# A change to a kernel

A Trainium2 kernel in Tile for eight cores. Each change is traced through the code before it is run; then its result is given, and at the end why.

## The inputs

From the reference program:

~~~python
kernel_name = 'mk_macaron_d1_jaxref_r8_aba1bb'
~~~

The reference program's inputs, by name, type and shape, before any split over the cores:

~~~text
L0_attn_x: bfloat16 [16, 256, 128]
L0_attn_w_q: bfloat16 [16, 128, 64]
L0_attn_w_k: bfloat16 [16, 128, 64]
L0_attn_w_v: bfloat16 [16, 128, 64]
L0_attn_w_o: bfloat16 [1024, 128]
L0_ffn_gate_weight: bfloat16 [8, 128]
L0_ffn_ln_gamma: bfloat16 [128]
L0_ffn_ln_beta: bfloat16 [128]
L0_ffn_wi: bfloat16 [8, 128, 512]
L0_ffn_wo: bfloat16 [8, 512, 128]
L0_ffn_conf_w1: bfloat16 [64, 128]
L0_ffn_conf_b1: bfloat16 [64]
L0_ffn_conf_w2: bfloat16 [1, 64]
L0_ffn_conf_b2: bfloat16 [1]
L0_ffn_comp_w: bfloat16 [1, 128]
L0_ffn_comp_b: bfloat16 [1]
~~~

## The kernel

This version passes the check below.

~~~python
import concourse.bass as bass
import concourse.tile as tile
from concourse import mybir
from concourse.libnrt import get_dma_mask_from_physical, logical_to_physical_core_id
from concourse.masks import make_identity
F32 = mybir.dt.float32
BF = mybir.dt.bfloat16
F16 = mybir.dt.float16
ALU = mybir.AluOpType
ACTF = mybir.ActivationFunctionType
AX = mybir.AxisListType
EPS = 1e-5
NE = 8
CAP = 256
NSLOT = 1024
LIM = 128
BIG = 16384.0
RLO, RHI = 1e-30, 1e30
I32 = mybir.dt.int32
ALL = [list(range(8))]
def input_shard_spec():
    return {"L0_attn_x": (("core_a", "core_b", "hbm"), None, None)}
def kernel(tc, ins, outs):
    nc = tc.nc
    ins = {k: v[tuple(slice(None) for _ in v.shape)] for k, v in ins.items()}
    outs = [o[tuple(slice(None) for _ in o.shape)] for o in outs]
    V, S, T, G = nc.vector, nc.scalar, nc.tensor, nc.gpsimd
    with (
        tc.sbuf_pool(name="cst", bufs=1) as cst,
        tc.sbuf_pool(name="wk", bufs=1) as wk,
        tc.sbuf_pool(name="rot", bufs=2) as rot,
        tc.psum_pool(name="pa", bufs=2) as pa,
        tc.psum_pool(name="pb", bufs=4) as pb,
        tc.manual_schedule(engines={mybir.EngineType.PE, mybir.EngineType.Activation, mybir.EngineType.DVE}),
    ):
        def psA(dtype=F32, w=1024):
            return pa.tile([128, w], dtype, name="psA", tag="psA")
        def psB(dtype=F32, w=512):
            return pb.tile([128, w], dtype, name="psB", tag="psB")
        X = wk.tile([128, 4, 128], BF, name="X")
        gw = cst.tile([10, 128], BF, name="gw")
        nc.sync.dma_start(out=X[:].rearrange("p (b r) h -> p b r h", b=2),
                          in_=ins["L0_attn_x"].rearrange("b (p r) h -> p b r h", r=2))
        nc.scalar.dma_start(out=gw[0:8, :], in_=ins["L0_ffn_gate_weight"])
        nc.scalar.dma_start(out=gw[8:9, :], in_=ins["L0_ffn_ln_gamma"].rearrange("(o h) -> o h", o=1))
        nc.sync.dma_start(out=gw[9:10, :], in_=ins["L0_ffn_ln_beta"].rearrange("(o h) -> o h", o=1))
        WI = cst.tile([128, NE, 512], BF, name="WI")
        WO = cst.tile([128, NE, 4, 128], BF, name="WO")
        nc.sync.dma_start(out=WI[:], in_=ins["L0_ffn_wi"].rearrange("e h i -> h e i"))
        nc.sync.dma_start(out=WO[:], in_=ins["L0_ffn_wo"].rearrange("e (p c) h -> p e c h", c=4))
        WQ = cst.tile([128, 16, 64], BF, name="WQ")
        WK = cst.tile([128, 16, 64], BF, name="WK")
        WV = cst.tile([128, 16, 64], BF, name="WV")
        WP = cst.tile([128, 8, 128], BF, name="WP")
        WIv = WI[:].rearrange("h e (i c) -> h e i c", c=4)
        S.preload_act_table_set("natural_log_exp_and_others")
        ones = cst.tile([128, 512], BF, name="ones")
        V.memset(ones[:], 1.0)
        nlim = cst.tile([128, 1], F32, name="nlim")
        V.memset(nlim[:], -float(LIM))
        mhalf = cst.tile([128, 2], F32, name="mhalf")
        V.memset(mhalf[:], -0.5)
        pid = V.partition_id()
        idb = cst.tile([128, 128], BF, name="idb")
        make_identity(nc, idb[:])
        tie = cst.tile([128, NE], F32, name="tie")
        G.iota(tie[:], pattern=[[1, NE]], base=0, channel_multiplier=0, allow_small_or_imprecise_dtypes=True)
        us = cst.tile([128, 128], BF, name="us")
        G.affine_select(out=us[:], in_=ones[:, 0:128], pattern=[[1, 128]], compare_op=ALU.is_gt, fill=0.0,
                        base=0, channel_multiplier=-1)
        ui = cst.tile([128, 128], BF, name="ui")
        G.affine_select(out=ui[:], in_=ones[:, 0:128], pattern=[[1, 128]], compare_op=ALU.is_ge, fill=0.0,
                        base=0, channel_multiplier=-1)
        usb = cst.tile([128, 128], BF, name="usb")
        G.affine_select(out=usb[:], in_=us[:], pattern=[[1, 128]], compare_op=ALU.not_equal, fill=-BIG,
                        base=0, channel_multiplier=-1)
        bigc = cst.tile([128, 16], BF, name="bigc")
        G.memset(bigc[:], BIG / 128)
        ec = cst.tile([128, 2, 8], BF, name="ec")
        G.iota(ec[:], pattern=[[0, 2], [1, 8]], base=0, channel_multiplier=0, allow_small_or_imprecise_dtypes=True)
        class Moe:
            pass
        def warm(n, w=512):
            p = psB()
            for _ in range(n):
                T.matmul(p[:, 0:w], ones[:, 0:128], ones[:, 0:w], start=True, stop=True)
        def m_new(x, nm):
            M = Moe()
            M.x, M.nm = x, nm
            for f in ("st", "mv", "r", "nb", "xn", "xnT", "mx", "oh", "d", "rk", "slot", "base", "pl", "pr", "cnt", "rx", "pd"):
                setattr(M, f, {})
            M.rkt = wk.tile([128, 4, 8], F32, name=nm + "rkt")
            M.gkt = wk.tile([128, 4], F32, name=nm + "gkt")
            M.dt = wk.tile([128, 4, 8], F32, name=nm + "dt")
            return M
        def tl(M, f, b, shape, dt=F32):
            if b in getattr(M, f):
                return getattr(M, f)[b]
            t = wk.tile(shape, dt, name=f"{M.nm}{f}{b}")
            getattr(M, f)[b] = t
            return t
        def m_stat(M, b, i):
            if i == 0:
                tl(M, "st", b, [128, 2, 6])
                tl(M, "mv", b, [128, 2, 2])
            V.bn_stats(out=M.st[b][:, i, :], in_=M.x[b][:, i, :])
            if i == 1:
                for k in range(2):
                    V.bn_aggr(out=M.mv[b][:, k, :], in_=M.st[b][:, k, :])
        def rsqrt(out, v, eps, nm):
            a = wk.tile([128, 2], F32, name=nm)
            G.tensor_scalar(out=a[:], in0=v, scalar1=eps, scalar2=None, op0=ALU.add)
            G.tensor_tensor(out=out, in0=a[:], in1=mhalf[:], op=ALU.pow)
        def m_rs(M, b, two=True):
            rx = tl(M, "rx", b, [128, 2])
            rsqrt(rx[:], M.mv[b][:, :, 1], EPS * EPS / (1.0 + EPS) if two else EPS, f"{M.nm}a{b}")
            if not two:
                M.r[b] = rx
        def m_r1(M, b):
            rsqrt(tl(M, "r", b, [128, 2])[:], M.mv[b][:, :, 1], EPS, f"{M.nm}a1{b}")
        def m_xn(M, b, engines):
            r, mv = M.rx[b], M.mv[b]
            xn = tl(M, "xn", b, [128, 2, 128], BF)
            if "S" in engines:
                nb = tl(M, "nb", b, [128, 2])
                V.scalar_tensor_tensor(out=nb[:], in0=mv[:, :, 0], scalar=-1.0, in1=r[:], op0=ALU.mult,
                                       op1=ALU.mult)
            for i in range(2):
                if engines[i] == "S":
                    S.activation(xn[:, i, :], M.x[b][:, i, :], ACTF.Identity, scale=r[:, i:i + 1],
                                 bias=nb[:, i:i + 1])
                else:
                    (V if engines[i] == "V" else G).tensor_scalar(
                        out=xn[:, i, :], in0=M.x[b][:, i, :], scalar1=mv[:, i, 0:1], scalar2=r[:, i:i + 1],
                        op0=ALU.subtract, op1=ALU.mult)
        def m_tr(M, b):
            pt = psB(BF, 1024)
            for i in range(2):
                T.transpose(pt[:, i * 128:(i + 1) * 128], M.xn[b][:, i, :], idb[:])
            xnT = tl(M, "xnT", b, [128, 256], BF)
            V.tensor_copy(xnT[:], pt[:, 0:256])
        def mm(o, l, rr, st=False, last=False):
            T.matmul(o, l, rr, start=st, stop=last, skip_group_check=True)
        def m_logit(M, b):
            pl = M.pl[b] = psB()
            for i, g in enumerate((bh, bl)):
                mm(pl[:, 0:16], ones[:, 0:128], g[:].rearrange("p j e -> p (j e)"), st=i == 0)
            for i in range(2):
                for g in (gh, gl):
                    mm(pl[:, 8 * i:8 * i + 8], M.xnT[b][:, i * 128:(i + 1) * 128], g[:], last=g is gl)
        def b8(t2):
            return t2.unsqueeze(2).to_broadcast([128, 2, 8])
        def be(t8):
            return t8.unsqueeze(1).to_broadcast([128, 2, 8])
        def m_top(M, b):
            L = M.pl[b][:, 0:16].rearrange("p (j e) -> p j e", j=2)
            mx = tl(M, "mx", b, [128, 2])
            V.tensor_reduce(out=mx[:], in_=L, axis=AX.X, op=ALU.max)
            oh = tl(M, "oh", b, [128, 2, 8], BF)
            V.tensor_tensor(out=oh[:], in0=L, in1=b8(mx[:]), op=ALU.is_ge)
            d = M.dt[:, 2 * b:2 * b + 2, :]
            V.tensor_tensor(out=d, in0=L, in1=b8(mx[:]), op=ALU.subtract)
            S.activation(d, d, ACTF.Exp)
        def m_rank0(M, b):
            pr = M.pr[b] = psB()
            mm(pr[:, 0:16], ones[:, 0:128], bigc[:], st=True)
            mm(pr[:, 16:32].rearrange("p (j e) -> p j e", j=2), ones[:, 0:128], ec[:])
            if b == 1:
                for q in range(2):
                    mm(pr[:, 0:32].rearrange("p (g e) -> p g e", g=4), ones[:, 0:128],
                       M.oh[0][:, q, :].unsqueeze(1).to_broadcast([128, 4, 8]))
        def m_rank(M, b):
            pr = M.pr[b]
            oh = M.oh[b]
            f = oh[:].rearrange("p j e -> p (j e)")
            both = pr[:, 0:32].rearrange("p (r j e) -> p r j e", r=2, j=2)
            mm(pr[:, 0:16], usb[:], f)
            mm(pr[:, 16:32], ui[:], f)
            mm(both[:, :, 0, :], us[:], be(oh[:, 1, :]))
            mm(both[:, :, 1, :], ui[:], be(oh[:, 0, :]), last=True)
            if b == 1:
                pc = psB()
                for q in range(4):
                    mm(pc[:, 0:8], ones[:, 0:128], M.oh[q // 2][:, q % 2, :], st=q == 0, last=q == 3)
                S.copy(tl(M, "cnt", 0, [128, 8])[:], pc[:, 0:8])
                M.over = wk.tile([128, 1], F32, name=M.nm + "ov")
                S.activation(wk.tile([128, 8], F32, name=M.nm + "oj")[:], pc[:, 0:8], ACTF.Relu, bias=nlim[:],
                             accum_out=M.over[:])
        def m_slot(M, b):
            pr = M.pr[b]
            sl = wk.tile([128, 2, 8], F32, name=f"{M.nm}sl{b}")
            V.tensor_copy(M.rkt[:, 2 * b:2 * b + 2, :], pr[:, 0:16].rearrange("p (j e) -> p j e", j=2))
            V.scalar_tensor_tensor(out=sl[:], in0=M.rkt[:, 2 * b:2 * b + 2, :], scalar=float(LIM),
                                   in1=pr[:, 16:32].rearrange("p (j e) -> p j e", j=2), op0=ALU.is_lt, op1=ALU.mult)
            V.tensor_reduce(out=tl(M, "slot", b, [128, 2])[:], in_=sl[:], axis=AX.X, op=ALU.add)
        def m_base(M, b):
            hr = wk.tile([128, 2, 2], F32, name=f"{M.nm}hr{b}")
            G.tensor_scalar(out=hr[:, 0, :], in0=M.r[b][:, 0:2], scalar1=0.5, scalar2=1.0, op0=ALU.mult, op1=ALU.add)
            G.tensor_tensor(out=hr[:, 1, :], in0=M.mv[b][:, :, 0], in1=M.r[b][:, 0:2], op=ALU.mult)
            G.tensor_scalar(out=hr[:, 1, :], in0=hr[:, 1, :], scalar1=-0.5, scalar2=None, op0=ALU.mult)
            base = tl(M, "base", b, [128, 2, 128])
            for i in range(2):
                G.tensor_scalar(out=base[:, i, :], in0=M.x[b][:, i, :], scalar1=hr[:, 0, i:i + 1],
                                scalar2=hr[:, 1, i:i + 1], op0=ALU.mult, op1=ALU.add)
        def m_dsel(M, hf, j):
            V.tensor_scalar(out=M.D[:, hf, j, :], in0=iota[:, hf * 512:(hf + 1) * 512],
                            scalar1=M.slot[j // 2][:, j % 2:j % 2 + 1], scalar2=None, op0=ALU.is_equal)
        def m_disp(M, hf, j):
            if j == 0:
                M.pd[hf] = psB()
            T.matmul(M.pd[hf][:], M.xn[j // 2][:, j % 2, :], M.D[:, hf, j, :], start=j == 0, stop=j == 3)
        def second(M):
            r2 = wk.tile([128, 4, 8], F32, name="o_r2", tag="o_r2")
            for b in range(2):
                rb = r2[:, 2 * b:2 * b + 2, :]
                V.tensor_scalar(out=rb, in0=M.rkt[:, 2 * b:2 * b + 2, :], scalar1=float(LIM - 1), scalar2=0.0, op0=ALU.subtract,
                                op1=ALU.max)
                V.tensor_tensor(out=rb, in0=rb, in1=M.oh[b][:], op=ALU.mult)
            with tc.For_i(0, NE, 1) as e:
                s2 = wk.tile([128, 4], F32, name="o_s2", tag="o_s2")
                V.tensor_copy(s2[:], r2[:, :, bass.ds(e, 1)].rearrange("p j o -> p (j o)"))
                D2 = wk.tile([128, 4, 128], BF, name="o_D2", tag="o_D2")
                p2 = psB()
                c2 = psB(BF, 1024)
                for j in range(4):
                    V.tensor_scalar(out=D2[:, j, :], in0=iota[:, 0:128], scalar1=s2[:, j:j + 1], scalar2=None,
                                    op0=ALU.is_equal)
                    T.matmul(p2[:, 0:128], M.xn[j // 2][:, j % 2, :], D2[:, j, :], start=j == 0, stop=j == 3)
                for j in range(4):
                    T.transpose(c2[:, j * 128:(j + 1) * 128], D2[:, j, :], idb[:])
                C2 = wk.tile([128, 512], BF, name="o_C2", tag="o_C2")
                V.tensor_copy(C2[:], c2[:, 0:512])
                X2 = wk.tile([128, 128], BF, name="o_X2", tag="o_X2")
                V.tensor_scalar(out=X2[:], in0=p2[:, 0:128], scalar1=gam, scalar2=bet, op0=ALU.mult, op1=ALU.add)
                wi2 = wk.tile([128, 512], BF, name="o_wi", tag="o_wi")
                V.tensor_copy(wi2[:], WI[:, bass.ds(e, 1), :].rearrange("h o i -> h (o i)"))
                wo2 = wk.tile([128, 4, 128], BF, name="o_wo", tag="o_wo")
                V.tensor_copy(wo2[:], WO[:, bass.ds(e, 1), :, :].rearrange("p o c h -> p (o c) h"))
                wi2v = wi2[:].rearrange("h (i c) -> h i c", c=4)
                h2 = psA()
                for c in range(4):
                    T.matmul(h2[:, c * 128:(c + 1) * 128], wi2v[:, :, c], X2[:], start=True, stop=True)
                H2 = wk.tile([128, 4, 128], BF, name="o_H2", tag="o_H2")
                S.activation(H2[:].rearrange("p c t -> p (c t)"), h2[:, 0:512], ACTF.Gelu)
                o2 = h2[:, 512:640]
                for c in range(4):
                    T.matmul(o2, H2[:, c, :], wo2[:, c, :], start=c == 0, stop=c == 3)
                e2 = wk.tile([128, 128], BF, name="o_e2", tag="o_e2")
                V.tensor_copy(e2[:], o2)
                q2 = psA()
                for j in range(4):
                    T.matmul(q2[:, j * 128:(j + 1) * 128], C2[:, j * 128:(j + 1) * 128], e2[:], start=True, stop=True)
                for j in range(4):
                    V.scalar_tensor_tensor(out=M.base[j // 2][:, j % 2, :], in0=q2[:, j * 128:(j + 1) * 128],
                                           scalar=M.gkt[:, j:j + 1], in1=M.base[j // 2][:, j % 2, :], op0=ALU.mult, op1=ALU.add)
        def m_alloc(M):
            M.D = wk.tile([128, 2, 4, 512], BF, name="D", tag="D")
            M.XT = [wk.tile([128, w], BF, name=f"XT{i}", tag=f"XT{i}") for i, w in enumerate((256, 256, 512))]
            M.C = wk.tile([128, NE, 512], BF, name="C", tag="C")
        def m_main(M, emit, done, pre=None, last=False):
            nm = M.nm
            D, XT, C = M.D, M.XT, M.C
            cnt = M.cnt[0]
            flag = wk.tile([128, 1], I32, name=nm + "flag")
            G.tensor_scalar(out=flag[:], in0=M.over[:], scalar1=0.5, scalar2=None, op0=ALU.is_gt)
            every = wk.tile([128, 8, 8], F32, name=nm + "every")
            with tc.collective(replica_groups=ALL, shared_outs=[every[:]], sems=1) as cc:
                (rs,) = cc.sems
                cc.remote_dma_broadcast_einops(every[:], cnt[:], remote_sem=rs, repeat="R p e -> S p R e")
                cc.wait_inc(rs, 16, acquire=[every[:]])
            S.preload_act_table(ACTF.Gelu)
            s16 = wk.tile([128, 4], F16, name=nm + "s16")
            phs, eos, pos = {}, {}, {}
            sm = wk.tile([128, 4], F32, name=nm + "sm")
            off = wk.tile([128, 8], F32, name=nm + "off")
            em = wk.tile([128, 8, 8], F32, name=nm + "em")
            wt = wk.tile([128, 4], F32, name=nm + "wt")
            gr = wk.tile([128, 4, 8], F32, name=nm + "gr")
            def gates(k):
                if k == 0:
                    V.tensor_reduce(out=sm[:], in_=M.dt[:], axis=AX.X, op=ALU.add)
                    V.tensor_tensor(out=em[:], in0=every[:].rearrange("p r e -> p e r"),
                                    in1=mask[:].unsqueeze(1).to_broadcast([128, 8, 8]), op=ALU.mult)
                elif k == 1:
                    V.reciprocal(wt[:], sm[:])
                    V.tensor_reduce(out=off[:], in_=em[:], axis=AX.X, op=ALU.add)
                elif k == 2:
                    V.tensor_tensor(out=gr[:], in0=M.rkt[:], in1=off[:].unsqueeze(1).to_broadcast([128, 4, 8]),
                                    op=ALU.add)
                    V.tensor_scalar(out=gr[:], in0=gr[:], scalar1=float(CAP), scalar2=0.5, op0=ALU.is_lt, op1=ALU.mult)
                else:
                    V.tensor_reduce(out=M.gkt[:], in_=gr[:], axis=AX.X, op=ALU.add)
                    V.tensor_tensor(out=M.gkt[:], in0=M.gkt[:], in1=wt[:], op=ALU.mult)
            def ffn1(k):
                ph = phs[k] = psA()
                for a in range(2):
                    e = 2 * k + a
                    q = (e % 2 if e < 4 else e % 4) * 128
                    for c in range(4):
                        o = a * 512 + c * 128
                        T.matmul(ph[:, o:o + 128], WIv[:, e, :, c], XT[min(k, 2)][:, q:q + 128], start=True, stop=True)
            Hs = {}
            def gelu(k):
                H = Hs[k] = rot.tile([128, 2, 4, 128], BF, name="H", bufs=3)
                S.activation(H[:].rearrange("p a c t -> p (a c t)"), phs[k][:], ACTF.Gelu)
            def ffn2(k):
                po = pos[k] = psB()
                for a in range(2):
                    for c in range(4):
                        T.matmul(po[:, a * 128:(a + 1) * 128], Hs[k][:, a, c, :], WO[:, 2 * k + a, c, :],
                                 start=c == 0, stop=c == 3)
            def evac(k):
                eo = eos[k] = rot.tile([128, 256], BF, name="eo", bufs=3)
                V.tensor_copy(eo[:], pos[k][:, 0:256])
            def onehots(k):
                for e in (2 * k, 2 * k + 1):
                    V.tensor_scalar(out=C[:, e, :], in0=bc[:], scalar1=pidx[:, e:e + 1], scalar2=None, op0=ALU.is_equal)
            def disp(hf):
                for j in range(4):
                    if (hf, j) not in done:
                        m_dsel(M, hf, j)
                for j in range(4):
                    if (hf, j) not in done:
                        m_disp(M, hf, j)
            disp(0)
            more = nc.values_load(flag[0:1, 0:1], min_val=0, max_val=1)
            for k in range(2):
                S.activation(XT[k][:], M.pd[0][:, k * 256:(k + 1) * 256], ACTF.Identity, scale=gam, bias=bet)
            if pre:
                pre()
            for b in range(2):
                if b not in M.base:
                    m_base(M, b)
            with tc.If(more > 0):
                for k in range(4):
                    gates(k)
                second(M)
            disp(1)
            V.tensor_scalar(out=XT[2][:], in0=M.pd[1][:], scalar1=gam, scalar2=bet, op0=ALU.mult, op1=ALU.add)
            for b in range(2):
                S.copy(s16[:, 2 * b:2 * b + 2], M.slot[b][:])
            ffn1(0)
            gelu(0)
            pbc = psB(F16, 1024)
            for j in range(4):
                T.transpose(pbc[:, j * 128:(j + 1) * 128], s16[:, j:j + 1].to_broadcast([128, 128]), id16[:])
            bc = wk.tile([128, 512], F16, name=nm + "bc")
            V.tensor_copy(bc[:], pbc[:, 0:512])
            ffn1(1)
            gelu(1)
            onehots(0)
            onehots(1)
            ffn1(2)
            gelu(2)
            ffn2(0)
            evac(0)
            onehots(2)
            gates(0)
            pcs = [psB(), psB()]
            def comb(k):
                for j in range(4):
                    for a in range(2):
                        i = j % 2
                        T.matmul(pcs[j // 2][:, i * 128:(i + 1) * 128], C[:, 2 * k + a, j * 128:(j + 1) * 128],
                                 eos[k][:, a * 128:(a + 1) * 128], start=(k == 0 and a == 0 and i == 0),
                                 stop=(k == 3 and a == 1), skip_group_check=True)
            ffn1(3)
            gelu(3)
            ffn2(1)
            comb(0)
            evac(1)
            gates(1)
            onehots(3)
            ffn2(2)
            comb(1)
            evac(2)
            gates(2)
            ffn2(3)
            comb(2)
            evac(3)
            gates(3)
            comb(3)
            if not last:
                S.preload_act_table_set("natural_log_exp_and_others")
            for b in range(2):
                for i in range(2):
                    emit(2 * b + i, pcs[b][:, i * 128:(i + 1) * 128], M.gkt[:, 2 * b + i:2 * b + i + 1], M.base[b][:, i, :])
        M1 = m_new([X[:, 0:2, :], X[:, 2:4, :]], "m1")
        for j in range(4):
            m_stat(M1, j // 2, j % 2)
        m_rs(M1, 0)
        m_rs(M1, 1)
        pgw = psB(BF, 1024)
        T.transpose(pgw[:, 0:10], gw[:], idb[0:10, 0:10])
        gate10 = cst.tile([128, 10], F32, name="gate10")
        S.copy(gate10[:], pgw[:, 0:10])
        gate, gam, bet = gate10[:, 0:8], gate10[:, 8:9], gate10[:, 9:10]
        G.tensor_scalar(out=gam, in0=gam, scalar1=(1.0 + EPS) ** -0.5, scalar2=None, op0=ALU.mult)
        gg = cst.tile([128, 8], F32, name="gg")
        G.tensor_scalar(out=gg[:], in0=gate, scalar1=gam, scalar2=None, op0=ALU.mult)
        gh = cst.tile([128, 8], BF, name="gh")
        gl = cst.tile([128, 8], BF, name="gl")
        G.tensor_copy(gh[:], gg[:])
        G.tensor_tensor(out=gl[:], in0=gg[:], in1=gh[:], op=ALU.subtract)
        bg = cst.tile([128, 8], F32, name="bg")
        G.tensor_scalar(out=bg[:], in0=gate, scalar1=bet, scalar2=None, op0=ALU.mult)
        G.tensor_scalar(out=tie[:], in0=tie[:], scalar1=-(2.0 ** -24), scalar2=None, op0=ALU.mult)
        G.tensor_tensor(out=bg[:], in0=bg[:], in1=tie[:], op=ALU.add)
        bh = cst.tile([128, 2, 8], BF, name="bh")
        bl = cst.tile([128, 2, 8], BF, name="bl")
        bgb = bg[:].unsqueeze(1).to_broadcast([128, 2, 8])
        G.tensor_copy(bh[:], bgb)
        G.tensor_tensor(out=bl[:], in0=bgb, in1=bh[:], op=ALU.subtract)
        iota = cst.tile([128, NSLOT], F16, name="iota")
        G.iota(iota[:], pattern=[[1, NSLOT]], base=1, channel_multiplier=0, allow_small_or_imprecise_dtypes=True)
        id16 = cst.tile([128, 128], F16, name="id16")
        G.tensor_copy(id16[:], idb[:])
        pidx = cst.tile([128, NE], F32, name="pidx")
        G.iota(pidx[:], pattern=[[128, NE]], base=1, channel_multiplier=1, allow_small_or_imprecise_dtypes=True)
        mtab = cst.tile([128, 8, 8], F32, name="mtab")
        G.memset(mtab[:], 1.0)
        G.affine_select(out=mtab[:], in_=mtab[:], pattern=[[1, 8], [-1, 8]], compare_op=ALU.is_gt, fill=0.0,
                        base=0, channel_multiplier=0)
        vaug = wk.tile([128, 4, 16, 65], BF, name="vaug")
        G.memset(vaug[:, :, :, 64:65], 1.0)
        m_xn(M1, 0, "VS")
        m_xn(M1, 1, "VS")
        m_r1(M1, 0)
        m_r1(M1, 1)
        warm(4)
        m_tr(M1, 0)
        m_tr(M1, 1)
        warm(1)
        m_logit(M1, 0)
        m_logit(M1, 1)
        m_rank0(M1, 0)
        m_top(M1, 0)
        m_top(M1, 1)
        warm(1)
        m_rank(M1, 0)
        m_rank0(M1, 1)
        m_rank(M1, 1)
        warm(3)
        m_slot(M1, 0)
        m_slot(M1, 1)
        for w, src in ((WQ, ins["L0_attn_w_q"].rearrange("h d k -> d h k")),
                       (WK, ins["L0_attn_w_k"].rearrange("h d k -> d h k")),
                       (WV, ins["L0_attn_w_v"].rearrange("h d k -> d h k")),
                       (WP, ins["L0_attn_w_o"].rearrange("(c p) d -> p c d", p=128))):
            V.memset(w[0:1, 0, 0:1], 0.0)
            nc.sync.dma_start(out=w[:], in_=src)
        m_alloc(M1)
        mask = cst.tile([128, 8], F32, name="mask")
        x1 = [wk.tile([128, 2, 128], F32, name=f"x1{b}") for b in range(2)]
        A = m_new(x1, "at")
        def emit1(j, pcj, wkj, basej):
            b, i = divmod(j, 2)
            V.scalar_tensor_tensor(out=x1[b][:, i, :], in0=pcj, scalar=wkj, in1=basej, op0=ALU.mult, op1=ALU.add)
            if i == 1:
                if b == 1:
                    m_xn(A, 0, "VS")
                m_stat(A, b, 0)
                m_stat(A, b, 1)
                m_rs(A, b, two=False)
        m_main(M1, emit1, (), pre=lambda: V.tensor_copy(
            mask[:], mtab[:, bass.ds(pid, 1), :].rearrange("p a r -> p (a r)")))
        base2 = {}
        x2 = [wk.tile([128, 2, 128], F32, name=f"x2{b}") for b in range(2)]
        QK = wk.tile([128, 16, 512], BF, name="QK")
        wqf = WQ[:].rearrange("d h k -> d (h k)")
        wkf = WK[:].rearrange("d h k -> d (h k)")
        wvf = WV[:].rearrange("d h k -> d (h k)")
        def a_base(b):
            hr = wk.tile([128, 2, 2], F32, name=f"athr{b}")
            G.tensor_scalar(out=hr[:, 0, :], in0=A.r[b][:, 0:2], scalar1=1.0, scalar2=None, op0=ALU.add)
            G.tensor_tensor(out=hr[:, 1, :], in0=A.mv[b][:, :, 0], in1=A.r[b][:, 0:2], op=ALU.mult)
            G.tensor_scalar(out=hr[:, 1, :], in0=hr[:, 1, :], scalar1=-1.0, scalar2=None, op0=ALU.mult)
            bs = base2[b] = wk.tile([128, 2, 128], F32, name=f"base2{b}")
            for i in range(2):
                G.tensor_scalar(out=bs[:, i, :], in0=x1[b][:, i, :], scalar1=hr[:, 0, i:i + 1],
                                scalar2=hr[:, 1, i:i + 1], op0=ALU.mult, op1=ALU.add)
        def vproj(j, hf, on_dve=False):
            p = psB()
            T.matmul(p[:], A.xnT[j // 2][:, (j % 2) * 128:(j % 2 + 1) * 128], wvf[:, hf * 512:(hf + 1) * 512],
                     start=True, stop=True)
            (V.tensor_copy if on_dve else S.copy)(vaug[:, j, hf * 8:(hf + 1) * 8, 0:64],
                                                  p[:].rearrange("p (h k) -> p h k", h=8))
        def qkproj(u):
            b, hp = divmod(u, 8)
            p = psB()
            ps = (p, psB() if u == 0 else p)
            for i, w in enumerate((wqf, wkf)):
                T.matmul(ps[i][:, i * 256:(i + 1) * 256], w[:, hp * 128:(hp + 1) * 128], A.xnT[b][:], start=True,
                         stop=True)
            if u == 0:
                V.tensor_copy(QK[:, u, 0:256], ps[0][:, 0:256])
                S.copy(QK[:, u, 256:512], ps[1][:, 256:512])
            else:
                V.tensor_copy(QK[:, u, :], p[:])
        PTs, zns, zts, paccs = {}, {}, {}, {}
        rcs = wk.tile([128, 16, 4], F32, name="rcs")
        def score(u):
            ps = psA()
            for mi in range(2):
                for a in range(2):
                    T.matmul(ps[:, a * 512 + mi * 256:a * 512 + mi * 256 + 256],
                             QK[64 * a:64 * a + 64, u, 256 + mi * 128:256 + mi * 128 + 128],
                             QK[64 * a:64 * a + 64, u, 0:256], start=True, stop=True)
            PT = PTs[u] = rot.tile([128, 2, 2, 256], BF, name="PT", bufs=3)
            S.activation(PT[:].rearrange("p a m q -> p (a m q)"), ps[:], ACTF.Exp, scale=0.125)
        def pv(u, mid=None):
            b, hp = divmod(u, 8)
            PT = PTs[u]
            pz = psB()
            for qt in range(2):
                for a in range(2):
                    o = (qt * 2 + a) * 65
                    for mi in range(2):
                        T.matmul(pz[:, o:o + 65], PT[:, a, mi, qt * 128:(qt + 1) * 128],
                                 vaug[:, 2 * b + mi, 2 * hp + a, :], start=mi == 0, stop=mi == 1)
            pzv = pz[:, 0:260].rearrange("p (g k) -> p g k", g=4)
            rc = rcs[:, u, :]
            V.reciprocal(rc, pzv[:, :, 64])
            if mid:
                mid()
            if hp % 2 == 0:
                zns[u // 2] = rot.tile([128, 2, 256], BF, name="zn", bufs=3)
            V.tensor_tensor(out=zns[u // 2][:, :, (hp % 2) * 128:(hp % 2 + 1) * 128].rearrange(
                                "p q (a k) -> p q a k", a=2),
                            in0=pzv[:, :, 0:64].rearrange("p (q a) k -> p q a k", q=2),
                            in1=rc.rearrange("p (q a) -> p q a", q=2).unsqueeze(3).to_broadcast([128, 2, 2, 64]),
                            op=ALU.mult)
        def ztr(g):
            pzt = psB(BF, 1024)
            for qt in range(2):
                for c in range(2):
                    T.transpose(pzt[:, (qt * 2 + c) * 128:(qt * 2 + c + 1) * 128],
                                zns[g][:, qt, c * 128:(c + 1) * 128], idb[:])
            zT = zts[g] = rot.tile([128, 512], BF, name="zT", bufs=6)
            V.tensor_copy(zT[:], pzt[:, 0:512])
        def zproj(g):
            b, k = divmod(g, 4)
            if k == 0:
                paccs[b] = psB()
            po = paccs[b]
            for qt in range(2):
                for c in range(2):
                    mm(po[:, qt * 128:(qt + 1) * 128], zts[g][:, (qt * 2 + c) * 128:(qt * 2 + c + 1) * 128],
                       WP[:, 2 * k + c, :], st=k == 0 and c == 0 and qt == 0, last=k == 3 and c == 1)
        M3 = m_new(x2, "m3")
        fin = [wk.tile([128, 7, 256], BF, name=f"fin{b}") for b in range(2)]
        def clear_fin(k):
            for f in fin:
                V.memset(f[0:1, k, 0:1], 0.0)
                G.memset(f[:, k, :], 0.0)
        def zout(b):
            for i in range(2):
                V.tensor_tensor(out=x2[b][:, i, :], in0=paccs[b][:, i * 128:(i + 1) * 128], in1=base2[b][:, i, :],
                                op=ALU.add)
        def attn_max():
            QKF = QK[:].rearrange("p u t -> p (u t)")
            VF = vaug[:].rearrange("p j h k -> p j (h k)")
            Z2 = wk.tile([128, 4, 1024], BF, name="g_Z")
            with tc.For_i(0, 8, 1) as hp:
                qk = wk.tile([128, 2, 512], BF, name="g_q", tag="g_q")
                vd = wk.tile([128, 4, 130], BF, name="g_v", tag="g_v")
                for b in range(2):
                    V.tensor_copy(qk[:, b, :], QKF[:, bass.ds(hp * 512 + b * 4096, 512)])
                V.tensor_copy(vd[:], VF[:, :, bass.ds(hp * 130, 130)])
                for b in range(2):
                    for a in range(2):
                        for qt in range(2):
                            p = slice(64 * a, 64 * a + 64)
                            ps = psB()
                            T.matmul(ps[:, 0:256], qk[p, b, qt * 128:qt * 128 + 128],
                                     qk[p, b, 256:512], start=True, stop=True)
                            nm = wk.tile([128, 1], F32, name="g_nm", tag="g_nm")
                            V.tensor_reduce(out=nm[:], in_=ps[:, 0:256], axis=AX.X, op=ALU.max)
                            V.tensor_scalar(out=nm[:], in0=nm[:], scalar1=-0.125, scalar2=None, op0=ALU.mult)
                            P = wk.tile([128, 256], BF, name="g_P", tag="g_P")
                            S.activation(P[:], ps[:, 0:256], ACTF.Exp, scale=0.125, bias=nm[:])
                            pt = psB(BF, 1024)
                            for mi in range(2):
                                T.transpose(pt[:, mi * 128:(mi + 1) * 128], P[:, mi * 128:(mi + 1) * 128], idb[:])
                            PT = wk.tile([128, 256], BF, name="g_PT", tag="g_PT")
                            V.tensor_copy(PT[:], pt[:, 0:256])
                            pz = psB()
                            for mi in range(2):
                                T.matmul(pz[:, 0:65], PT[:, mi * 128:(mi + 1) * 128],
                                         vd[:, 2 * b + mi, a * 65:a * 65 + 65],
                                         start=mi == 0, stop=mi == 1)
                            rc = wk.tile([128, 1], F32, name="g_rc", tag="g_rc")
                            V.reciprocal(rc[:], pz[:, 64:65])
                            V.tensor_scalar(out=Z2[:, 2 * b + qt, bass.ds(hp * 128 + a * 64, 64)],
                                            in0=pz[:, 0:64], scalar1=rc[:], scalar2=None, op0=ALU.mult)
            for j in range(4):
                zt = wk.tile([128, 1024], BF, name="g_zt", tag="g_zt")
                pt = psB(BF, 1024)
                for c in range(8):
                    T.transpose(pt[:, c * 128:(c + 1) * 128], Z2[:, j, c * 128:(c + 1) * 128], idb[:])
                V.tensor_copy(zt[:], pt[:])
                po = psB()
                for c in range(8):
                    T.matmul(po[:, 0:128], zt[:, c * 128:(c + 1) * 128], WP[:, c, :], start=c == 0, stop=c == 7)
                V.tensor_tensor(out=x2[j // 2][:, j % 2, :], in0=po[:, 0:128], in1=base2[j // 2][:, j % 2, :], op=ALU.add)
        m_xn(A, 1, "GG")
        warm(5)
        m_tr(A, 0)
        warm(1)
        qkproj(0)
        qkproj(1)
        vproj(0, 0)
        score(0)
        vproj(1, 0)
        qkproj(2)
        a_base(0)
        a_base(1)
        todo = {
            1: [lambda: m_tr(A, 1)],
            2: [lambda: vproj(0, 1)],
            3: [lambda: vproj(1, 1), lambda: clear_fin(0), lambda: clear_fin(1)],
            4: [lambda: clear_fin(2)],
            5: [lambda: vproj(2, 0), lambda: clear_fin(3)],
            6: [lambda: vproj(3, 0), lambda: clear_fin(4)],
            7: [lambda: vproj(2, 1), lambda: clear_fin(5)],
            8: [lambda: vproj(3, 1), lambda: clear_fin(6)],
            11: [lambda: [zproj(g) for g in range(4)], lambda: zout(0), lambda: m_stat(M3, 0, 0), lambda: m_stat(M3, 0, 1)],
            12: [lambda: m_rs(M3, 0), lambda: m_xn(M3, 0, "GG")],
            13: [lambda: m_r1(M3, 0)],
            14: [lambda: m_base(M3, 0)],
            15: [lambda: ztr(6), lambda: m_tr(M3, 0), lambda: m_alloc(M3)],
        }
        for u in range(16):
            if u + 1 < 16:
                score(u + 1)
            nxt = (lambda: qkproj(u + 3)) if u + 3 < 16 else None
            if u > 0:
                pv(u - 1, nxt)
            else:
                nxt()
            if u >= 4 and u % 2 == 0:
                ztr((u - 4) // 2)
            for f in todo.get(u, ()):
                f()
        inr = wk.tile([128, 64], BF, name="inr")
        aflag = wk.tile([128, 1], I32, name="aflag")
        def in_range():
            rcf = rcs[:].rearrange("p u g -> p (u g)")
            V.tensor_scalar(out=inr[:], in0=rcf, scalar1=RLO, scalar2=None, op0=ALU.is_ge)
            V.scalar_tensor_tensor(out=inr[:], in0=rcf, scalar=RHI, in1=inr[:], op0=ALU.is_le, op1=ALU.mult)
        m_logit(M3, 0)
        zproj(4)
        pv(15)
        zproj(5)
        zproj(6)
        m_top(M3, 0)
        m_rank0(M3, 0)
        ztr(7)
        m_rank(M3, 0)
        in_range()
        warm(1)
        zproj(7)
        zout(1)
        pok = psB()
        T.matmul(pok[:, 0:64], ones[:, 0:128], inr[:], start=True, stop=True)
        lowest = wk.tile([128, 1], F32, name="lowest")
        V.tensor_reduce(out=lowest[:], in_=pok[:, 0:64], axis=AX.X, op=ALU.min)
        warm(6)
        m_stat(M3, 1, 0)
        V.tensor_scalar(out=aflag[:], in0=lowest[:], scalar1=127.5, scalar2=None, op0=ALU.is_lt)
        m_stat(M3, 1, 1)
        m_rs(M3, 1)
        m_slot(M3, 0)
        unsafe = nc.values_load(aflag[0:1, 0:1], min_val=0, max_val=1)
        with tc.If(unsafe > 0):
            attn_max()
            for b in range(2):
                m_stat(M3, b, 0)
                m_stat(M3, b, 1)
                m_rs(M3, b)
            m_xn(M3, 0, "SG")
            m_tr(M3, 0)
            m_logit(M3, 0)
            m_top(M3, 0)
            m_rank0(M3, 0)
            m_rank(M3, 0)
            m_slot(M3, 0)
            m_r1(M3, 0)
            m_base(M3, 0)
        m_xn(M3, 1, "VS")
        m_dsel(M3, 0, 0)
        m_dsel(M3, 0, 1)
        warm(2)
        m_r1(M3, 1)
        m_tr(M3, 1)
        m_disp(M3, 0, 0)
        m_dsel(M3, 1, 0)
        m_logit(M3, 1)
        m_rank0(M3, 1)
        m_disp(M3, 0, 1)
        m_disp(M3, 1, 0)
        m_top(M3, 1)
        m_dsel(M3, 1, 1)
        m_rank(M3, 1)
        m_disp(M3, 1, 1)
        warm(2)
        m_slot(M3, 1)
        x3 = [wk.tile([128, 2, 128], BF, name=f"x3{b}") for b in range(2)]
        def emit3(j, pcj, wkj, basej):
            V.scalar_tensor_tensor(out=x3[j // 2][:, j % 2, :], in0=pcj, scalar=wkj, in1=basej, op0=ALU.mult, op1=ALU.add)
        m_main(M3, emit3, ((0, 0), (0, 1), (1, 0), (1, 1)), last=True)
        o = outs[0].rearrange("(r b) (p a) h -> p r b (a h)", b=2, a=2)
        with tc.collective(replica_groups=ALL, shared_outs=[fin[0][:], fin[1][:]], sems=2) as cc:
            for arm in tc.SwitchCoreId([mybir.EngineType.Pool], n=128):
                rank = arm.logical % 8
                phys = [logical_to_physical_core_id(arm.logical - rank + q) for q in range(8)]
                masks = [get_dma_mask_from_physical(phys[q], phys[0]) for q in range(8)]
                if rank:
                    for b in range(2):
                        cc.remote_dma(fin[b][:, rank - 1, :], x3[b][:].rearrange("p j h -> p (j h)"),
                                      remote_sem=cc.sems[b], pid=phys[0] % 8, routing_id=arm.pa.rid,
                                      dma_engine_mask=masks[rank])
                else:
                    cc.wait_entry_barrier(synchronizes=[fin[0][:], fin[1][:]])
                    for b in range(2):
                        cc.wait_inc(cc.sems[b], sum(bin(m).count("1") for m in masks[1:]), acquire=[fin[b][:]])
        for b in range(2):
            nc.scalar.dma_start(out=o[:, 0, b], in_=x3[b][:].rearrange("p a h -> p (a h)"))
        for b in range(2):
            nc.sync.dma_start(out=o[:, 1:8, b], in_=fin[b][:])
~~~

## The check

Each version is built for the chip and then run in the instruction-level simulator with its race detector on. The run must end, and the outputs must be finite and agree with the reference within bounds. A version can fail by a data race, a semaphore race, a deadlock, NaN or inf, wrong values, a read of memory that it has not written, or a refusal by the build. The simulator fills memory that was never written with NaN and refuses most reads of bytes that still belong to an earlier tile. Tile gives a tile its slot at its first write; tiles of one tag take their slots in the order in which the code first writes them, while other ready work may be reordered; a deadlock over slots is found when the kernel is built. The race detector takes semaphore waits and drains, with what follows from them, as order. Queue order serves between TensorE's matmuls and transposes, except in the row-tile case below; on another engine it does not order a compute instruction's write after an earlier compute instruction's read, whatever the distance. It also counts as data races, when nothing orders them, two engines on one PSUM bank and 32-partition quadrant, reads included; two matmuls from different row tiles of one tiling mode into one bank and quadrant; and two Pool instructions in which different Q7 cores both read or both write the same 16 partitions, the cores being counted from each operand's start partition. A wait on an engine's compute instruction covers its earlier compute instructions. Most reads of SBUF or PSUM bytes last written under another tensor's name are refused, padding included.

## Change 1, to the kernel above

~~~diff
--- before.py
+++ after.py
@@ -56,10 +56,10 @@
         S.preload_act_table_set("natural_log_exp_and_others")
         ones = cst.tile([128, 512], BF, name="ones")
         V.memset(ones[:], 1.0)
-        nlim = cst.tile([128, 1], F32, name="nlim")
-        V.memset(nlim[:], -float(LIM))
-        mhalf = cst.tile([128, 2], F32, name="mhalf")
-        V.memset(mhalf[:], -0.5)
+        eps1 = cst.tile([128, 1], F32, name="eps1")
+        V.memset(eps1[:], EPS)
+        eps2 = cst.tile([128, 1], F32, name="eps2")
+        V.memset(eps2[:], EPS * EPS)
         pid = V.partition_id()
         idb = cst.tile([128, 128], BF, name="idb")
         make_identity(nc, idb[:])
@@ -107,17 +107,19 @@
             if i == 1:
                 for k in range(2):
                     V.bn_aggr(out=M.mv[b][:, k, :], in_=M.st[b][:, k, :])
-        def rsqrt(out, v, eps, nm):
-            a = wk.tile([128, 2], F32, name=nm)
-            G.tensor_scalar(out=a[:], in0=v, scalar1=eps, scalar2=None, op0=ALU.add)
-            G.tensor_tensor(out=out, in0=a[:], in1=mhalf[:], op=ALU.pow)
         def m_rs(M, b, two=True):
-            rx = tl(M, "rx", b, [128, 2])
-            rsqrt(rx[:], M.mv[b][:, :, 1], EPS * EPS / (1.0 + EPS) if two else EPS, f"{M.nm}a{b}")
+            a = wk.tile([128, 2], F32, name=f"{M.nm}a{b}")
+            if two:
+                S.activation(a[:], M.mv[b][:, :, 1], ACTF.Ln, scale=1.0 + EPS, bias=eps2[:])
+            else:
+                S.activation(a[:], M.mv[b][:, :, 1], ACTF.Ln, bias=eps1[:])
+            S.activation(tl(M, "rx", b, [128, 2])[:], a[:], ACTF.Exp, scale=-0.5)
             if not two:
-                M.r[b] = rx
+                M.r[b] = M.rx[b]
         def m_r1(M, b):
-            rsqrt(tl(M, "r", b, [128, 2])[:], M.mv[b][:, :, 1], EPS, f"{M.nm}a1{b}")
+            a = wk.tile([128, 2], F32, name=f"{M.nm}a1{b}")
+            S.activation(a[:], M.mv[b][:, :, 1], ACTF.Ln, bias=eps1[:])
+            S.activation(tl(M, "r", b, [128, 2])[:], a[:], ACTF.Exp, scale=-0.5)
         def m_xn(M, b, engines):
             r, mv = M.rx[b], M.mv[b]
             xn = tl(M, "xn", b, [128, 2, 128], BF)
@@ -183,15 +185,15 @@
                 for q in range(4):
                     mm(pc[:, 0:8], ones[:, 0:128], M.oh[q // 2][:, q % 2, :], st=q == 0, last=q == 3)
                 S.copy(tl(M, "cnt", 0, [128, 8])[:], pc[:, 0:8])
-                M.over = wk.tile([128, 1], F32, name=M.nm + "ov")
-                S.activation(wk.tile([128, 8], F32, name=M.nm + "oj")[:], pc[:, 0:8], ACTF.Relu, bias=nlim[:],
-                             accum_out=M.over[:])
         def m_slot(M, b):
             pr = M.pr[b]
             sl = wk.tile([128, 2, 8], F32, name=f"{M.nm}sl{b}")
             V.tensor_copy(M.rkt[:, 2 * b:2 * b + 2, :], pr[:, 0:16].rearrange("p (j e) -> p j e", j=2))
             V.scalar_tensor_tensor(out=sl[:], in0=M.rkt[:, 2 * b:2 * b + 2, :], scalar=float(LIM),
                                    in1=pr[:, 16:32].rearrange("p (j e) -> p j e", j=2), op0=ALU.is_lt, op1=ALU.mult)
+            if b == 1:
+                M.over = wk.tile([128, 1], F32, name=M.nm + "ov")
+                V.tensor_reduce(out=M.over[:], in_=M.cnt[0][:], axis=AX.X, op=ALU.max)
             V.tensor_reduce(out=tl(M, "slot", b, [128, 2])[:], in_=sl[:], axis=AX.X, op=ALU.add)
         def m_base(M, b):
             hr = wk.tile([128, 2, 2], F32, name=f"{M.nm}hr{b}")
@@ -221,7 +223,7 @@
                 V.tensor_copy(s2[:], r2[:, :, bass.ds(e, 1)].rearrange("p j o -> p (j o)"))
                 D2 = wk.tile([128, 4, 128], BF, name="o_D2", tag="o_D2")
                 p2 = psB()
-                c2 = psB(BF, 1024)
+                c2 = psA(BF, 2048)
                 for j in range(4):
                     V.tensor_scalar(out=D2[:, j, :], in0=iota[:, 0:128], scalar1=s2[:, j:j + 1], scalar2=None,
                                     op0=ALU.is_equal)
@@ -237,17 +239,17 @@
                 wo2 = wk.tile([128, 4, 128], BF, name="o_wo", tag="o_wo")
                 V.tensor_copy(wo2[:], WO[:, bass.ds(e, 1), :, :].rearrange("p o c h -> p (o c) h"))
                 wi2v = wi2[:].rearrange("h (i c) -> h i c", c=4)
-                h2 = psA()
+                h2 = psB()
                 for c in range(4):
                     T.matmul(h2[:, c * 128:(c + 1) * 128], wi2v[:, :, c], X2[:], start=True, stop=True)
                 H2 = wk.tile([128, 4, 128], BF, name="o_H2", tag="o_H2")
                 S.activation(H2[:].rearrange("p c t -> p (c t)"), h2[:, 0:512], ACTF.Gelu)
-                o2 = h2[:, 512:640]
+                o2 = p2[:, 128:256]
                 for c in range(4):
                     T.matmul(o2, H2[:, c, :], wo2[:, c, :], start=c == 0, stop=c == 3)
                 e2 = wk.tile([128, 128], BF, name="o_e2", tag="o_e2")
                 V.tensor_copy(e2[:], o2)
-                q2 = psA()
+                q2 = h2
                 for j in range(4):
                     T.matmul(q2[:, j * 128:(j + 1) * 128], C2[:, j * 128:(j + 1) * 128], e2[:], start=True, stop=True)
                 for j in range(4):
@@ -262,7 +264,7 @@
             D, XT, C = M.D, M.XT, M.C
             cnt = M.cnt[0]
             flag = wk.tile([128, 1], I32, name=nm + "flag")
-            G.tensor_scalar(out=flag[:], in0=M.over[:], scalar1=0.5, scalar2=None, op0=ALU.is_gt)
+            G.tensor_scalar(out=flag[:], in0=M.over[:], scalar1=float(LIM), scalar2=None, op0=ALU.is_gt)
             every = wk.tile([128, 8, 8], F32, name=nm + "every")
             with tc.collective(replica_groups=ALL, shared_outs=[every[:]], sems=1) as cc:
                 (rs,) = cc.sems
@@ -324,8 +326,9 @@
                         m_disp(M, hf, j)
             disp(0)
             more = nc.values_load(flag[0:1, 0:1], min_val=0, max_val=1)
-            for k in range(2):
+            def xt(k):
                 S.activation(XT[k][:], M.pd[0][:, k * 256:(k + 1) * 256], ACTF.Identity, scale=gam, bias=bet)
+            xt(0)
             if pre:
                 pre()
             for b in range(2):
@@ -335,6 +338,7 @@
                 for k in range(4):
                     gates(k)
                 second(M)
+            xt(1)
             disp(1)
             V.tensor_scalar(out=XT[2][:], in0=M.pd[1][:], scalar1=gam, scalar2=bet, op0=ALU.mult, op1=ALU.add)
             for b in range(2):
@@ -388,14 +392,11 @@
         M1 = m_new([X[:, 0:2, :], X[:, 2:4, :]], "m1")
         for j in range(4):
             m_stat(M1, j // 2, j % 2)
-        m_rs(M1, 0)
-        m_rs(M1, 1)
         pgw = psB(BF, 1024)
         T.transpose(pgw[:, 0:10], gw[:], idb[0:10, 0:10])
         gate10 = cst.tile([128, 10], F32, name="gate10")
         S.copy(gate10[:], pgw[:, 0:10])
         gate, gam, bet = gate10[:, 0:8], gate10[:, 8:9], gate10[:, 9:10]
-        G.tensor_scalar(out=gam, in0=gam, scalar1=(1.0 + EPS) ** -0.5, scalar2=None, op0=ALU.mult)
         gg = cst.tile([128, 8], F32, name="gg")
         G.tensor_scalar(out=gg[:], in0=gate, scalar1=gam, scalar2=None, op0=ALU.mult)
         gh = cst.tile([128, 8], BF, name="gh")
@@ -411,6 +412,8 @@
         bgb = bg[:].unsqueeze(1).to_broadcast([128, 2, 8])
         G.tensor_copy(bh[:], bgb)
         G.tensor_tensor(out=bl[:], in0=bgb, in1=bh[:], op=ALU.subtract)
+        m_rs(M1, 0)
+        m_rs(M1, 1)
         iota = cst.tile([128, NSLOT], F16, name="iota")
         G.iota(iota[:], pattern=[[1, NSLOT]], base=1, channel_multiplier=0, allow_small_or_imprecise_dtypes=True)
         id16 = cst.tile([128, 128], F16, name="id16")
~~~

### Trace

1. The diff, in order.
- Constants: `nlim`, `mhalf` go; `eps1`, `eps2`, [128,1] F32, are memset on V.
- `rsqrt` goes; `m_rs` and `m_r1` become Ln then Exp on S, through `a` [128,2].
- `m_rank`: the Relu with `accum_out` into `M.over` goes.
- `m_slot`, b==1: V max-reduces `M.cnt[0]` into `M.over`.
- `second`: `c2` moves from tag psB to psA; `h2` from psA to psB; `o2` becomes `p2[:, 128:256]`; `q2` is `h2`.
- `flag`: threshold 0.5 becomes 128.
- `xt(1)` moves behind the If; `xt(0)` stays in front.
- The `gam` scaling goes; the M1 `m_rs` calls move below `bl`.

2. Removed names. `mhalf` was read only in `rsqrt`, `nlim` only in the Relu, and `rsqrt` only in `m_rs` and `m_r1`. All those readers are gone. `eps1` and `eps2` are written whole by `V.memset` before the first `m_rs`, so the bias reads have a writer under that name. Closed.

3. Arithmetic. With two=True the old factor was (var + EPS²/(1+EPS))^-0.5, with `gam` scaled by (1+EPS)^-0.5. The new one is exp(-0.5·ln((1+EPS)·var + EPS²)), the product of the two, with `gam` unscaled. Do all readers of `gam` pair with such an xn? `gg`, `xt`, `XT[2]` and `X2` serve M1 and M3 only, both two=True. A takes two=False, giving (var+EPS)^-0.5 as before, and does not use `gam`. `bh` and `bl` come from `bet` and are untouched. At var=0 the Ln argument is 1e-10, which is positive, so no inf arises. `m_base` reads `M.r`, whose value is also unchanged. The Trainium skill measures exp off by up to 165 ULP, about 2e-5 relative, well below the bf16 rounding of xn. A routing near-tie could still move, a small risk that stays open.

4. Activation tables. Is Ln in the active set at each call? The first set is `natural_log_exp_and_others`, which the ScalarE page of the Trainium skill lists with both exp and ln. M1's `m_rs` and `m_r1` run under it. In `emit1` the calls follow `S.preload_act_table_set(...)`, since last=False. M3's calls all precede the `S.preload_act_table(ACTF.Gelu)` of its own `m_main`. The If on `unsafe` uses Exp and Ln. The same page says the back end puts a load before any activation that needs one, so a wrong set would not be read.

5. Order of first write. In `emit1`, j=1 (b=0, i=1) runs `m_rs(A,0)`, setting `M.rx[0]` and `M.r[0]`. At j=3 `m_xn(A,0,"VS")` reads `M.rx[0]`, then `m_rs(A,1)`. For M3, `m_rs(M3,0)` at u=12 precedes its `m_xn`, and `m_r1(M3,0)` at u=13 precedes `m_base` at u=14. For M1, `m_rs` now stands before `m_xn(M1,0,"VS")`. Every read has its writer earlier. Tile names: "m1a0" and "m1a1" against "m1a10" and "m1a11" do not collide.

6. Can the ACT order form a cycle? ACT is manually ordered. At u=12 the Ln waits for `m_stat(M3,0,1)` on DVE, which waits for `zout(0)`, so for `zproj(0..3)` on PE. Those need `ztr(3)` at u=10 and `pv(7)` at u=8, fed by `score(7)`, whose Exp is far ahead of the Ln on ACT. `score(13)` precedes it too. Nothing earlier needs the Ln. At the start, `S.copy(gate10)` waits on a transpose of DMA data, then Ln waits on statistics. No cycle.

7. `M.over`. `m_rank(M,1)` makes `cnt` by `S.copy` from `pc`; `m_slot(M,1)` comes later and V reads SBUF [128,8] F32. In M3, `m_slot(M3,0)` may run twice, but the b==1 branch runs once. Test: max>128 against the old sum of relu(cnt-128)>0.5; counts are integers, so 128 gives 0 both ways and 129 gives 1 both ways. All partitions hold the count, thanks to the all-ones left operand.

8. PSUM slots. psA is 2 buffers of 4 KiB (4 banks), psB 4 of 2 KiB (4 banks). `psA(BF, 2048)` is 4096 bytes, no growth; the transposes fill bytes 0 to 1023, one bank, with BF out of BF in. Live psB at the If in M1: `pd[0]`, now held for `xt(1)`, plus `p2` and `h2`: 3. In M3 `pd[1]` was filled before by `m_disp(M3,1,0)` and `(1,1)`, so it is live as well: `pd[0]`, `pd[1]`, `p2`, `h2`: exactly 4. Is a fifth held? `pl[1]` is last read in `m_top(M3,1)`, `pr[1]` in `m_slot(M3,1)`, `pc` by `S.copy`, `pok` by the lowest reduce, `paccs` by `zout`, and warm tiles have no reader. All precede the If on their engines. So 4 of 4 fits; had `c2` stayed in psB it would have been 5. psA holds `c2` alone there, as the score tiles are read and `phs` comes later. After the If, `disp(1)` in M1 takes `pd[1]` with `pd[0]` released by `xt(1)`, and the later psB use is unchanged.

9. Bank sharing within `second`. Does the start of `o2` harm `p2[:, 0:128]`? Four dispatch matmuls finish that group at j==3; V reads it into `X2`; `X2` feeds `h2`, then `H2`, then the o2 matmuls. The data chain orders PE behind V, and cleared bits leave data alone, as the PSUM page states. Does `q2` overwrite `h2` too soon? `e2` depends on `o2`, on `H2`, so the Gelu read is done. Each q2 matmul is start and stop on its own 128 columns, so cleared bits cost nothing; 4×128 fp32 fills 2 KiB exactly. On the next trip, `p2` and `h2` are rewritten behind the loop's barrier.

10. `xt(1)`. `pd[0]` columns 256 to 511 are unwritten between, and `XT[1]` is first read in `ffn1(1)`, afterwards. Only ACT reads that bank, and nothing writes it between `xt(0)` and `xt(1)`, so no two engines meet there in between. `second` does not use XT.

11. Weighing. Riskiest is the `pd[0]` hold across the If in M3, closed by `c2 = psA(BF, 2048)`, which leaves precisely four psB tiles. Next are routing ties under Ln/Exp rounding. No step reached a failure, so the forecast is that the version should run clean and agree.

Verdict before the run: it passes the check (chance of passing: 84 in 100).

### Result

The version passed the check.

## Why change 1 passed

A near version deadlocked:

~~~text
concourse.bass_interp.DeadlockException: Deadlock detected!
Tile psB_409 (needed by I-380, BassTileConditionalBlock from kernel.py::338) is waiting for a slot of tag 'psB' (without tag= or offset=, a tile's tag is its name) of pool 'pb' (bufs=4); only 1 of that tag's slots is held (by psB_345), but this control-flow block can't start until as many are free as its body uses.
If the tiles on a line above must be live at the same time, raise bufs= for their tag or give some of them another tag.
Core 0, ins I-454, InstActivation from kernel.py::331 deadlocked waiting for instruction I-380, BassTileConditionalBlock from kernel.py::338 to start in instruction I-454
[cut]
~~~

From that version to this one:

~~~diff
--- before.py
+++ after.py
@@ -224,5 +224,5 @@
                 D2 = wk.tile([128, 4, 128], BF, name="o_D2", tag="o_D2")
                 p2 = psB()
-                c2 = psB(BF, 1024)
+                c2 = psA(BF, 2048)
                 for j in range(4):
                     V.tensor_scalar(out=D2[:, j, :], in0=iota[:, 0:128], scalar1=s2[:, j:j + 1], scalar2=None,
@@ -245,11 +245,10 @@
                 H2 = wk.tile([128, 4, 128], BF, name="o_H2", tag="o_H2")
                 S.activation(H2[:].rearrange("p c t -> p (c t)"), h2[:, 0:512], ACTF.Gelu)
-                o2t = psB()
-                o2 = o2t[:, 0:128]
+                o2 = p2[:, 128:256]
                 for c in range(4):
                     T.matmul(o2, H2[:, c, :], wo2[:, c, :], start=c == 0, stop=c == 3)
                 e2 = wk.tile([128, 128], BF, name="o_e2", tag="o_e2")
                 V.tensor_copy(e2[:], o2)
-                q2 = psB()
+                q2 = h2
                 for j in range(4):
                     T.matmul(q2[:, j * 128:(j + 1) * 128], C2[:, j * 128:(j + 1) * 128], e2[:], start=True, stop=True)
~~~

The riskiest spot is the psB budget of the `tc.If(more > 0)` block. Moving `xt(1)` behind the block keeps `M.pd[0]` in a psB slot while the block waits to start. The message states the rule that decides: the block "can't start until as many are free as its body uses".

In the near version the body of `second` takes psB tiles for `p2`, `c2`, `h2`, `o2t` and `q2`, five allocations for a tag with bufs=4. The message finds only one slot held, by psB_345, yet the block I-380 waits, and activation I-454 waits for I-380 to start. That I-454 is `xt(1)` and psB_345 is `pd[0]` is likely; the message names neither. The held tile is then freed only by an instruction standing behind the block: a cycle found while building.

Here `c2 = psA(BF, 2048)`, `o2 = p2[:, 128:256]` and `q2 = h2` leave two psB tiles, `p2` and `h2`. Beside `pd[0]`, and in M3 also `pd[1]`, that makes at most four. The sharing is safe because `o2` follows `H2`, hence `X2` and the read of `p2`; and `q2` follows `e2`, hence the Gelu read of `h2`.

On a chip. No chip run of this version is shown, and a pass in the simulator leaves that open.

The trace in hindsight. The forecast was right. Step 8 decided it: `pd[0]`, `pd[1]`, `p2`, `h2` fill 4 of 4 in M3, and step 9 closed the sharing of `p2` and `h2`. Step 8's "had `c2` stayed in psB it would have been 5" agrees with the rule, though the near version also had `o2t` and `q2` as psB tiles. Step 4's "The If on `unsafe` uses Exp and Ln" is true but incomplete: that block also runs `m_xn(M3, 0, "SG")`, so Identity too. Step 9's "behind the loop's barrier" rests on Tile's default back edge. The open doubt in step 3, routing ties, is settled for this input only.

To carry over. When a reader of a PSUM tile moves behind a Tile If whose body does not use that tile, count the slots of its tag still held at the block by tiles that the body does not use, plus those the body uses, against bufs, since the block can't start while the two together exceed bufs.
